# A change to a kernel

A Trainium2 kernel in Tile for eight cores. Each change is traced through the code before it is run; then its result is given, and at the end why.

## The inputs

From the reference program:

~~~python
kernel_name = 'mk_adaln_d1_jaxref_r8_1c12f7'
~~~

The reference program's inputs, by name, type and shape, before any split over the cores:

~~~text
L0_attn_hidden_states: bfloat16 [4, 512, 256]
L0_attn_Wq: bfloat16 [2048, 256]
L0_attn_bq: bfloat16 [2048]
L0_attn_Wk: bfloat16 [2048, 256]
L0_attn_bk: bfloat16 [2048]
L0_attn_Wv: bfloat16 [2048, 256]
L0_attn_bv: bfloat16 [2048]
L0_attn_Wo: bfloat16 [256, 2048]
L0_attn_bo: bfloat16 [256]
L0_ffn_W_fc: bfloat16 [1024, 256]
L0_ffn_W_proj: bfloat16 [256, 1024]
L0_c: bfloat16 [4, 256]
L0_wmod: bfloat16 [256, 1536]
~~~

## The kernel

This version passes the check below. Lines that stand in the diff are not repeated here, as marked.

~~~python
import numpy as np
import ml_dtypes
from concourse import mybir
import concourse.bass as bass
from concourse.libnrt import (
    PhysicalAddress,
    get_dma_mask_from_physical,
    logical_to_physical_core_id,
)
from concourse.masks import make_identity
F = mybir.dt.float32
B = mybir.dt.bfloat16
A = mybir.AluOpType
AF = mybir.ActivationFunctionType
X = mybir.AxisListType.X
# ... lines 16 to 22 stand in the diff
    return {
        "L0_attn_hidden_states": (bat, None, None),
        "L0_c": (bat, None),
        "L0_attn_Wq": ("hbm", None),
        "L0_attn_Wk": ("hbm", None),
        "L0_attn_Wv": ("hbm", None),
        "L0_attn_bq": ("hbm",),
        "L0_attn_bk": ("hbm",),
        "L0_attn_bv": ("hbm",),
        "L0_attn_Wo": (None, "hbm"),
        "L0_ffn_W_fc": (all8, None),
        "L0_ffn_W_proj": (None, all8),
    }
def _tables():
    d = np.arange(0, 128, 2, dtype=np.float32)
    inv = (1.0 / (np.float32(10000.0) ** (d / np.float32(128)))).astype(np.float32)
    fr = inv[:, None] * np.arange(512, dtype=np.float32)[None, :]
    cs = np.stack([np.cos(fr), np.sin(fr)], 1)
    cs = np.concatenate([cs, cs], 0).astype(ml_dtypes.bfloat16)
    sel = np.zeros((2, 128, 2), np.float32)
    sel[0, :, 0] = 1.0
    sel[1, :, 1] = 1.0
    return cs, sel
def kernel(tc, ins, outs):
    nc = tc.nc
    V, S, G, T = nc.vector, nc.scalar, nc.gpsimd, nc.tensor
    cs_np, sel_np = _tables()
    cs_d = nc.inline_tensor(cs_np, name="rope_tab")
    sel_d = nc.inline_tensor(sel_np, name="half_sel")
    x_d = ins["L0_attn_hidden_states"]
    Wq, Wk, Wv, Wo = (ins["L0_attn_W" + n] for n in "qkvo")
    bq, bk, bv, bo = (ins["L0_attn_b" + n] for n in "qkvo")
    Wfc, Wpj = ins["L0_ffn_W_fc"], ins["L0_ffn_W_proj"]
    c_d, wm_d = ins["L0_c"], ins["L0_wmod"]
# ... lines 57 to 74 stand in the diff
        wo = cp.tile([128, 2, 1024], B, name="wo")
# ... lines 76 to 91 stand in the diff
        nc.sync.dma_start(out=wk[:, 4:8], in_=wk_r[:, 4:8])
        wfc = cp.tile([128, 256], B, name="wfc")
# ... lines 94 to 192 stand in the diff
                V.tensor_tensor(t1[:].rearrange("p a b t -> p (a b) t"), r4, cs[:, 0:1].to_broadcast([128, 4, 512]), A.mult)
                V.tensor_tensor(t2[:].rearrange("p a b t -> p (a b) t"), r4, cs[:, 1:2].to_broadcast([128, 4, 512]), A.mult)
                V.tensor_tensor(qk[:, p, 0], t1[:, 0], t2[:, 1], A.subtract)
# ... lines 196 to 240 stand in the diff
                s4 = wp.tile([128, 4], F, name="s4", tag="s4")
                V.tensor_reduce(s4[:], src[n].rearrange("p (g e) -> p g e", g=4), X, A.add, apply_absolute_value=True)
                sb = wp.tile([128, 4], B, name="sb4", tag="sb4")
                V.tensor_scalar(sb[:], s4[:], 1.0 / 64.0, 1e-8, A.mult, A.max)
                th = wp.tile([128, 4], F, name="th", tag="th")
                V.tensor_scalar(th[:], sb[:], 0.501953125, None, A.mult)
                thn = wp.tile([128, 4], F, name="thn", tag="thn")
                V.tensor_scalar(thn[:], sb[:], -0.501953125, None, A.mult)
# ... lines 249 to 392 stand in the diff
~~~

## The check

Each version is built for the chip and then run in the instruction-level simulator with its race detector on. The run must end, and the outputs must be finite and agree with the reference within bounds. A version can fail by a data race, a semaphore race, a deadlock, NaN or inf, wrong values, a read of memory that it has not written, or a refusal by the build. The simulator fills memory that was never written with NaN and refuses most reads of bytes that still belong to an earlier tile. Tile gives a tile its slot at its first write; tiles of one tag take their slots in the order in which the code first writes them, while other ready work may be reordered; a deadlock over slots is found when the kernel is built.

## Change 1, to the kernel above

~~~diff
--- before.py
+++ after.py
@@ -16,7 +16,7 @@
 POOL = mybir.EngineType.Pool
 PSUM = bass.MemoryType.PSUM
 SC = 128.0 ** -0.5
-CHUNKS = [(3, 2), (1, 0)]
+CHUNKS = [(2, 3), (0, 1)]
 def input_shard_spec():
     all8 = ("core_a", "core_b", "hbm")
     bat = ("core_a", "core_b")
@@ -57,18 +57,26 @@
     with (
         tc.tile_pool(name="const", bufs=1) as cp,
         tc.tile_pool(name="work", bufs=2) as wp,
-        tc.tile_pool(name="psb", bufs=2, space=PSUM) as pb,
         tc.tile_pool(name="pss", bufs=2, space=PSUM) as pS,
-        tc.tile_pool(name="psp", bufs=1, space=PSUM) as pP,
+        tc.tile_pool(name="psp", bufs=2, space=PSUM) as pP,
         tc.tile_pool(name="psc", bufs=1, space=PSUM) as pC,
     ):
         x_sb = cp.tile([128, 4, 256], B, name="x_sb")
-        nc.sync.dma_start(out=x_sb[:], in_=x_d[0].rearrange("(c p) i -> p c i", p=128))
-        rows = cp.tile([26, 128], B, name="rows")
-        nc.scalar.dma_start(out=rows[24:26, :], in_=c_d[0].rearrange("(k d) -> k d", d=128))
+        x_r = x_d[0].rearrange("(c p) i -> p c i", p=128)
+        nc.sync.dma_start(out=x_sb[:, 0:2], in_=x_r[:, 0:2])
+        cT = cp.tile([128, 2], B, name="cT")
+        nc.scalar.dma_start(out=cT[:], in_=c_d[0].rearrange("(k p) -> p k", p=128), allow_slow_non_contiguous=True)
+        nc.sync.dma_start(out=x_sb[:, 2:4], in_=x_r[:, 2:4])
+        rows = cp.tile([24, 128], B, name="rows")
+        for r0, bb in ((0, bq), (8, bk)):
+            for two in range(2):
+                nc.gpsimd.dma_start(
+                    out=rows[r0 + 4 * two : r0 + 4 * two + 4, :].rearrange("p (h d) -> p h d", h=2),
+                    in_=bb[:].rearrange("(p h two d) -> two p h d", h=2, two=2, d=64)[two],
+                )
+        nc.gpsimd.dma_start(out=rows[16:24, :], in_=bv[:].rearrange("(h d) -> h d", d=128))
         wm = cp.tile([128, 2, 1536], B, name="wm")
         wm_r = wm_d[:, :].rearrange("(k p) j -> p k j", p=128)
-        nc.scalar.dma_start(out=wm[:, :, 0:512], in_=wm_r[:, :, 0:512])
         wq = cp.tile([128, 8, 256], B, name="wq")
         wk = cp.tile([128, 8, 256], B, name="wk")
         wv = cp.tile([128, 8, 256], B, name="wv")
@@ -76,16 +84,10 @@
         wq_r = Wq[:, :].rearrange("(h d) i -> d h i", d=128)
         wk_r = Wk[:, :].rearrange("(h d) i -> d h i", d=128)
         wv_r = Wv[:, :].rearrange("(h d) i -> d h i", d=128)
+        cs = cp.tile([128, 2, 512], B, name="cs")
         nc.sync.dma_start(out=wq[:, 0:4], in_=wq_r[:, 0:4])
-        nc.sync.dma_start(out=wk[:, 0:4], in_=wk_r[:, 0:4])
-        for r0, bb in ((0, bq), (8, bk)):
-            for two in range(2):
-                nc.scalar.dma_start(
-                    out=rows[r0 + 4 * two : r0 + 4 * two + 4, :].rearrange("p (h d) -> p h d", h=2),
-                    in_=bb[:].rearrange("(p h two d) -> two p h d", h=2, two=2, d=64)[two],
-                )
-        nc.scalar.dma_start(out=rows[16:24, :], in_=bv[:].rearrange("(h d) -> h d", d=128))
-        cs = cp.tile([128, 2, 512], B, name="cs")
+        nc.scalar.dma_start(out=wk[:, 0:4], in_=wk_r[:, 0:4])
+        nc.sync.dma_start(out=wm[:, :, 0:512], in_=wm_r[:, :, 0:512])
         nc.sync.dma_start(out=cs[:], in_=cs_d[:])
         nc.sync.dma_start(out=wv[:], in_=wv_r)
         nc.sync.dma_start(out=wq[:, 4:8], in_=wq_r[:, 4:8])
@@ -94,99 +96,73 @@
         wpj = cp.tile([128, 2, 128], B, name="wpj")
         nc.sync.dma_start(out=wfc[:], in_=Wfc[:, :])
         nc.sync.dma_start(out=wpj[:], in_=Wpj[:, :].rearrange("(k p) h -> p k h", p=128))
+        nc.sync.dma_start(out=wm[:, :, 512:1536], in_=wm_r[:, :, 512:1536])
         nc.sync.dma_start(out=wo[:], in_=Wo[:, :].rearrange("(k p) o -> p k o", p=128))
-        nc.sync.dma_start(out=wm[:, :, 512:1536], in_=wm_r[:, :, 512:1536])
         bo_b = cp.tile([128, 256], B, name="bo_b")
         nc.sync.dma_start(out=bo_b[:], in_=bo[:].rearrange("(o j) -> o j", o=1).to_broadcast([128, 256]))
         sel = cp.tile([128, 2], F, name="sel")
         pid = nc.sync.partition_id()
         nc.sync.dma_start(out=sel[:], in_=sel_d[bass.ds(pid % 2, 1)].rearrange("o p s -> p (o s)"))
+        hf = cp.tile([128, 4], F, name="hf")
+        G.memset(hf[:], -0.5)
         idt = cp.tile([128, 128], B, name="idt")
         make_identity(nc, idt[:])
         msk = cp.tile([128, 128], B, name="msk")
         G.memset(msk[:], 0.0)
         G.affine_select(out=msk[:], in_=msk[:], pattern=[[-1, 128]], compare_op=A.is_ge, fill=-1.0e9, base=0, channel_multiplier=1)
-        idf = cp.tile([128, 128], F, name="idf")
-        G.memset(idf[:], 0.0)
-        G.affine_select(out=idf[:], in_=idf[:], pattern=[[-1, 128]], compare_op=A.not_equal, fill=1.0, base=0, channel_multiplier=1)
-        hf = cp.tile([128, 4], F, name="hf")
-        G.memset(hf[:], -0.5)
         one1 = cp.tile([1, 128], B, name="one1")
         G.memset(one1[:], 1.0)
-        fin = cp.tile([128, 8, 2, 256], B, name="fin")
-        G.memset(fin[:].rearrange("p a b c -> p (a b c)"), 0.0)
         every = cp.tile([128, 8, 512], B, name="every")
         recv = cp.tile([128, 2, 256], B, name="recv")
+        fin = cp.tile([128, 2, 8, 256], B, name="fin")
         with tc.collective(replica_groups=[list(range(8))], shared_outs=[every[:], recv[:], fin[:]], sems=5) as cc:
             s_w, s_x, s_f = cc.sems[0], cc.sems[1:3], cc.sems[3:5]
+            ce = cp.tile([128, 2], F, name="ce")
+            sT = cp.tile([128, 2], B, name="sT")
+            S.activation(ce[:], cT[:], AF.Exp, scale=-1.0)
+            V.tensor_scalar(ce[:], ce[:], 1.0, None, A.add)
+            V.reciprocal(ce[:], ce[:])
+            V.tensor_tensor(sT[:], ce[:], cT[:], A.mult)
             st = cp.tile([128, 4, 6], F, name="st")
             mv = cp.tile([128, 4, 2], F, name="mv")
             rs = cp.tile([128, 4], F, name="rs")
             ve = cp.tile([128, 4], F, name="ve")
+            xn = cp.tile([128, 4, 256], B, name="xn")
             for c in range(4):
                 V.bn_stats(st[:, c], x_sb[:, c])
             for c in range(4):
                 V.bn_aggr(mv[:, c], st[:, c])
             V.tensor_scalar(ve[:], mv[:, :, 1], 1e-5, None, A.add)
             G.tensor_tensor(rs[:], ve[:], hf[:], A.pow)
-            xn = cp.tile([128, 4, 256], B, name="xn")
             for c in range(4):
                 V.tensor_scalar(xn[:, c], x_sb[:, c], mv[:, c, 0:1], rs[:, c : c + 1], A.subtract, A.mult)
-            rt_ps = pb.tile([128, 1024], B, name="rt_ps", tag="big")
-            T.transpose(rt_ps[:, 0:26], rows[:], idt[0:26, 0:26])
-            rT = cp.tile([128, 26], F, name="rT")
-            V.tensor_copy(rT[:], rt_ps[:, 0:26])
-            bqs = cp.tile([128, 8], F, name="bqs")
-            V.tensor_scalar(bqs[:], rT[:, 0:8], SC, None, A.mult)
-            ce = cp.tile([128, 2], F, name="ce")
-            S.activation(ce[:], rT[:, 24:26], AF.Exp, scale=-1.0)
-            V.tensor_scalar(ce[:], ce[:], 1.0, None, A.add)
-            V.reciprocal(ce[:], ce[:])
-            sT = cp.tile([128, 2], B, name="sT")
-            V.tensor_tensor(sT[:], ce[:], rT[:, 24:26], A.mult)
-            m_ps = pb.tile([128, 512], F, name="m_ps", tag="big")
-            for j in range(4):
-                for k in range(2):
-                    T.matmul(m_ps[:, j : j + 1], wm[:, k, 128 * j : 128 * j + 128], sT[:, k : k + 1], start=(k == 0), stop=(k == 1))
-            m1 = cp.tile([128, 4], F, name="m1")
-            V.tensor_copy(m1[:, 0:2], m_ps[:, 0:2])
-            V.tensor_scalar(m1[:, 2:4], m_ps[:, 2:4], 1.0, None, A.add)
-            hT = cp.tile([128, 2, 512], B, name="hT")
-            h_ps = pb.tile([128, 2, 512], B, name="h_ps", tag="big")
-            for c in range(4):
-                for k in range(2):
-                    T.transpose(h_ps[:, k, 128 * c : 128 * c + 128], xn[:, c, 128 * k : 128 * k + 128], idt[:])
-            V.tensor_scalar(hT[:, 0], h_ps[:, 0], m1[:, 2:3], m1[:, 0:1], A.mult, A.add)
-            S.activation(hT[:, 1], h_ps[:, 1], AF.Identity, bias=m1[:, 1:2], scale=m1[:, 3:4])
             wT = cp.tile([128, 4, 2, 2, 2, 2, 64], B, name="wT")
             wvT = cp.tile([128, 2, 1024], B, name="wvT")
             woT = cp.tile([128, 8, 256], B, name="woT")
             def wqk_T(p):
                 for wi, w in enumerate((wq, wk)):
-                    tp = pb.tile([128, 2, 2, 2, 64], B, name="tp", tag="big")
+                    tp = pP.tile([128, 2, 2, 2, 64], B, name="tp", tag="ptp")
                     for k in range(2):
                         for h in range(2):
                             T.transpose(tp[:, k, h].rearrange("p a b -> p (a b)"), w[:, 2 * p + h, 128 * k : 128 * k + 128], idt[:])
                     for k in range(2):
                         (S.copy if wi else V.tensor_copy)(wT[:, p, wi, k].rearrange("p two h d -> p h two d"), tp[:, k])
             def wv_T(half):
-                tp = pb.tile([128, 2, 4, 128], B, name="tp", tag="big")
+                tp = pP.tile([128, 2, 4, 128], B, name="tp", tag="ptp")
                 for k in range(2):
                     for h in range(4):
                         T.transpose(tp[:, k, h], wv[:, 4 * half + h, 128 * k : 128 * k + 128], idt[:])
-                V.tensor_copy(wvT[:, :, 512 * half : 512 * half + 512], tp[:].rearrange("p k h d -> p k (h d)"))
+                (S.copy if half else V.tensor_copy)(wvT[:, :, 512 * half : 512 * half + 512], tp[:].rearrange("p k h d -> p k (h d)"))
             qk = cp.tile([128, 4, 2, 2, 512], B, name="qk")
             def qkproj(p):
                 raw = wp.tile([128, 2, 2, 512], B, name="raw", tag="raw")
                 for two in range(2):
+                    ps = pS.tile([128, 2, 512], F, name="pj", tag="sp")
                     for wi in range(2):
-                        ps = pb.tile([128, 512], F, name="pj", tag="big")
                         for k in range(2):
-                            T.matmul(ps[:], wT[:, p, wi, k, two].rearrange("p h d -> p (h d)"), hT[:, k], start=(k == 0), stop=(k == 1))
-                        if wi == 0:
-                            S.activation(raw[:, two, 0], ps[:], AF.Identity, bias=bqs[:, 4 * two + p : 4 * two + p + 1], scale=SC)
-                        else:
-                            S.activation(raw[:, two, 1], ps[:], AF.Identity, bias=rT[:, 8 + 4 * two + p : 9 + 4 * two + p])
+                            T.matmul(ps[:, wi], wT[:, p, wi, k, two].rearrange("p h d -> p (h d)"), hT[:, k], start=(k == 0), stop=(k == 1))
+                    S.activation(raw[:, two, 0], ps[:, 0], AF.Identity, bias=bqs[:, 4 * two + p : 4 * two + p + 1], scale=SC)
+                    S.activation(raw[:, two, 1], ps[:, 1], AF.Identity, bias=rT[:, 8 + 4 * two + p : 9 + 4 * two + p])
                 t1 = wp.tile([128, 2, 2, 512], B, name="t1", tag="t1")
                 t2 = wp.tile([128, 2, 2, 512], B, name="t2", tag="t2")
                 r4 = raw[:].rearrange("p a b t -> p (a b) t")
@@ -196,45 +172,202 @@
                 V.tensor_tensor(qk[:, p, 1], t1[:, 1], t2[:, 0], A.add)
             v_sb = cp.tile([128, 4, 1024], B, name="v_sb")
             def vproj(c):
+                ps = pS.tile([128, 2, 512], F, name="pv", tag="sp")
                 for half in range(2):
-                    ps = pb.tile([128, 512], F, name="pv", tag="big")
                     for k in range(2):
-                        T.matmul(ps[:], hT[:, k, 128 * c : 128 * c + 128], wvT[:, k, 512 * half : 512 * half + 512], start=(k == 0), stop=(k == 1))
-                    S.copy(v_sb[:, c, 512 * half : 512 * half + 512], ps[:])
+                        T.matmul(ps[:, half], hT[:, k, 128 * c : 128 * c + 128], wvT[:, k, 512 * half : 512 * half + 512], start=(k == 0), stop=(k == 1))
+                S.copy(v_sb[:, c], ps[:].rearrange("p a b -> p (a b)"))
             wqk_T(0)
+            rt_ps = pP.tile([128, 1024], B, name="rt_ps", tag="ptp")
+            T.transpose(rt_ps[:, 0:24], rows[:], idt[0:24, 0:24])
+            rT = cp.tile([128, 24], F, name="rT")
+            V.tensor_copy(rT[:], rt_ps[:, 0:24])
+            bqs = cp.tile([128, 8], F, name="bqs")
+            V.tensor_scalar(bqs[:], rT[:, 0:8], SC, None, A.mult)
+            m_ps = pC.tile([128, 256], F, name="m_ps", tag="cx")
+            for j in range(4):
+                for k in range(2):
+                    T.matmul(m_ps[:, j : j + 1], wm[:, k, 128 * j : 128 * j + 128], sT[:, k : k + 1], start=(k == 0), stop=(k == 1))
+            m1 = cp.tile([128, 4], F, name="m1")
+            V.tensor_copy(m1[:, 0:2], m_ps[:, 0:2])
+            V.tensor_scalar(m1[:, 2:4], m_ps[:, 2:4], 1.0, None, A.add)
+            hT = cp.tile([128, 2, 512], B, name="hT")
+            h_ps = pP.tile([128, 2, 512], B, name="h_ps", tag="ptp")
+            for c in range(4):
+                for k in range(2):
+                    T.transpose(h_ps[:, k, 128 * c : 128 * c + 128], xn[:, c, 128 * k : 128 * k + 128], idt[:])
+            V.tensor_scalar(hT[:, 0], h_ps[:, 0], m1[:, 2:3], m1[:, 0:1], A.mult, A.add)
+            S.activation(hT[:, 1], h_ps[:, 1], AF.Identity, bias=m1[:, 1:2], scale=m1[:, 3:4])
+            items = [(3, 0, 1), (3, 1, 1), (3, 2, 1), (3, 3, 1), (2, 0, 1), (2, 1, 1), (2, 2, 1), (2, 3, 1), (1, 0, 2), (1, 2, 2), (0, 0, 4)]
+            state = {}
+            def scores(i):
+                j, p0, np_ = items[i]
+                w = 128 * (j + 1)
+                nh = 2 * np_
+                W = 512 // np_
+                sp = pS.tile([128, nh, W], F, name="sp", tag="sp")
+                for q in range(np_):
+                    p = p0 + q
+                    for two in range(2):
+                        for hh in range(2):
+                            b0 = 64 * hh
+                            T.matmul(sp[:, hh * np_ + q, 0:w], qk[b0 : b0 + 64, p, two, 0, 128 * j : 128 * j + 128], qk[b0 : b0 + 64, p, two, 1, 0:w], start=(two == 0), stop=False)
+                    for hh in range(2):
+                        T.matmul(sp[:, hh * np_ + q, 128 * j : w], idt[:], msk[:], start=False, stop=True)
+                nm = wp.tile([128, 8], F, name="nm", tag="nm", bufs=4)
+                V.tensor_reduce(nm[:, 0:nh], sp[:, :, 0:w], X, A.max, negate=True)
+                P = wp.tile([128, nh, W], B, name="P", tag="P", bufs=3)
+                Pn = wp.tile([128, nh, W], B, name="Pn", tag="Pn", bufs=3)
+                l = wp.tile([128, 8], F, name="l", tag="l", bufs=4)
+                for h in range(nh):
+                    S.activation(P[:, h, 0:w], sp[:, h, 0:w], AF.Exp, bias=nm[:, h : h + 1], accum_out=l[:, h : h + 1])
+                V.reciprocal(l[:, 0:nh], l[:, 0:nh])
+                G.tensor_tensor(Pn[:, :, 0:w], P[:, :, 0:w], l[:, 0:nh, None].to_broadcast([128, nh, w]), A.mult)
+                state[i] = Pn
+            def transp(i):
+                j, p0, np_ = items[i]
+                nh, nb = 2 * np_, j + 1
+                Pn = state[i]
+                tp = pP.tile([128, nh, 4 // np_, 128], B, name="ptp", tag="ptp")
+                for h in range(nh):
+                    for b in range(nb):
+                        T.transpose(tp[:, h, b], Pn[:, h, 128 * b : 128 * b + 128], idt[:])
+                PT = wp.tile([128, nh, 4 // np_, 128], B, name="PT", tag="PT", bufs=2)
+                V.tensor_copy(PT[:, :, 0:nb], tp[:, :, 0:nb])
+                state[i] = PT
+            def context(i):
+                j, p0, np_ = items[i]
+                nb = j + 1
+                PT = state[i]
+                if p0 == 0:
+                    op = pC.tile([128, 256], F, name="op", tag="op")
+                    state["op", j] = op
+                    T.matmul(op[:], one1[:], be[:], start=True, stop=False)
+                op = state["op", j]
+                for q0 in range(0, np_, 2):
+                    nq = min(2, np_)
+                    cx = pC.tile([128, 2 * nq, 128], F, name="cx", tag="cx")
+                    for q in range(nq):
+                        for hh in range(2):
+                            h = 2 * (p0 + q0 + q) + hh
+                            for b in range(nb):
+                                T.matmul(cx[:, 2 * q + hh], v_sb[:, b, 128 * h : 128 * h + 128], PT[:, hh * np_ + q0 + q, b], start=(b == 0), stop=(b == nb - 1))
+                    cxs = wp.tile([128, 2 * nq, 128], B, name="cxs", tag="cxs", bufs=3)
+                    S.copy(cxs[:], cx[:])
+                    for q in range(2 * nq):
+                        h = 2 * (p0 + q0) + q
+                        T.matmul(op[:], cxs[:, q], woT[:, h], start=False, stop=(h == 7))
+                if p0 + np_ == 4:
+                    finish_tile(j)
+            def finish_tile(j):
+                ci = 0 if j >= 2 else 1
+                ja, jb = CHUNKS[ci]
+                op = state["op", j]
+                base = bases[ci]
+                if j == jb:
+                    snd0 = wp.tile([128, 256], F, name="snd0", tag="snd0")
+                    state["snd0", ci] = snd0
+                    V.tensor_scalar(snd0[:], op[:], sel[:, 0:1], None, A.mult)
+                    V.scalar_tensor_tensor(base[:], op[:], sel[:, 1:2], base[:], A.mult, A.add)
+                    return
+                snd = wp.tile([128, 256], B, name="snd", tag="snd")
+                V.scalar_tensor_tensor(snd[:], op[:], sel[:, 1:2], state["snd0", ci][:], A.mult, A.add)
+                for arm in tc.SwitchCoreId([POOL], n=128):
+                    pa = arm.pa
+                    cc.remote_dma(recv[:, ci], snd[:], remote_sem=s_x[ci], pid=pa.pnc ^ 1, routing_id=pa.rid, dma_engine_mask=get_dma_mask_from_physical(pa.phys, pa.phys ^ 1))
+                cc.wait_inc(s_x[ci], 16, acquire=[recv[:, ci]])
+                V.scalar_tensor_tensor(base[:], op[:], sel[:, 0:1], base[:], A.mult, A.add)
+                x1 = wp.tile([128, 256], F, name="x1", tag="x1")
+                V.tensor_tensor(x1[:], base[:], recv[:, ci], A.add)
+                state["x1", ci] = x1
+            def ffn(ci):
+                x1 = state["x1", ci]
+                st2 = wp.tile([128, 6], F, name="st2", tag="st2")
+                mv2 = wp.tile([128, 2], F, name="mv2", tag="mv2")
+                ve2 = wp.tile([128, 2], F, name="ve2", tag="ve2")
+                V.bn_stats(st2[:], x1[:])
+                V.bn_aggr(mv2[:], st2[:])
+                V.tensor_scalar(ve2[:, 0:1], mv2[:, 1:2], 1e-5, None, A.add)
+                G.tensor_tensor(ve2[:, 1:2], ve2[:, 0:1], hf[:, 0:1], A.pow)
+                x2 = wp.tile([128, 256], B, name="x2", tag="x2")
+                V.tensor_scalar(x2[:], x1[:], mv2[:, 0:1], ve2[:, 1:2], A.subtract, A.mult)
+                hp = pP.tile([128, 2, 128], B, name="hp", tag="ptp")
+                for k in range(2):
+                    T.transpose(hp[:, k], x2[:, 128 * k : 128 * k + 128], idt[:])
+                h2 = wp.tile([128, 2, 128], B, name="h2", tag="h2")
+                V.tensor_scalar(h2[:, 0], hp[:, 0], m2[:, 2:3], m2[:, 0:1], A.mult, A.add)
+                S.activation(h2[:, 1], hp[:, 1], AF.Identity, bias=m2[:, 1:2], scale=m2[:, 3:4])
+                hq = wp.tile([128, 8, 128], B, name="hq", tag="hq")
+                up = pS.tile([128, 8, 128], F, name="up", tag="sp")
+                for half in range(2):
+                    for r in range(4 * half, 4 * half + 4):
+                        for k in range(2):
+                            T.matmul(up[:, r], every[:, r, 128 * k : 128 * k + 128], h2[:, k], start=(k == 0), stop=(k == 1))
+                    rl = wp.tile([128, 4, 128], B, name="rl", tag="rl")
+                    S.activation(rl[:], up[:, 4 * half : 4 * half + 4], AF.Relu)
+                    V.tensor_tensor(hq[:, 4 * half : 4 * half + 4], rl[:], rl[:], A.mult)
+                gp = pC.tile([128, 128], F, name="gp", tag="cx")
+                fo = pC.tile([128, 256], F, name="fo", tag="op")
+                for r in range(8):
+                    T.matmul(gp[:], hq[:, r], hq[:, r], start=(r == 0), stop=(r == 7))
+                for r in range(8):
+                    T.matmul(fo[:], hq[:, r], w2g[:, r], start=(r == 0), stop=(r == 7))
+                jk = wp.tile([128, 128], F, name="jk", tag="jk")
+                sq = wp.tile([128, 2], F, name="sq", tag="sq")
+                V.tensor_tensor(jk[:], gp[:], idt[:], A.mult)
+                V.reduce_sum(sq[:, 0:1], jk[:], axis=X)
+                V.tensor_scalar(sq[:, 0:1], sq[:, 0:1], 1.0 / 1024.0, 1.1920928955078125e-07, A.mult, A.add)
+                G.tensor_tensor(sq[:, 1:2], sq[:, 0:1], hf[:, 0:1], A.pow)
+                V.scalar_tensor_tensor(fin[:, ci, 0], fo[:], sq[:, 1:2], x1[:], A.mult, A.add)
+                for arm in tc.SwitchCoreId([POOL], n=512):
+                    pa, r = arm.pa, arm.logical % 8
+                    b0 = arm.logical % 128 - r
+                    phys = [logical_to_physical_core_id(b0 + q, arm.node_id_4, trn_type="TRN2") for q in range(8)]
+                    t0 = PhysicalAddress.from_phys(phys[0])
+                    if r:
+                        cc.remote_dma(fin[:, ci, r], fin[:, ci, 0], remote_sem=s_f[ci], pid=t0.pnc, routing_id=t0.rid, dma_engine_mask=get_dma_mask_from_physical(pa.phys, t0.phys))
+                    else:
+                        n = sum(bin(get_dma_mask_from_physical(q, t0.phys)).count("1") for q in phys[1:])
+                        cc.wait_inc(s_f[ci], n, acquire=[fin[:, ci]])
+                j0 = CHUNKS[ci][0]
+                o_r = outs[0].rearrange("b (c p) i -> p b c i", p=128)
+                f_r = fin[:, ci].rearrange("p (b h) i -> p b h i", h=2)
+                for h, eng in enumerate((nc.sync, nc.scalar)):
+                    eng.dma_start(out=o_r[:, :, j0 + h], in_=f_r[:, :, h])
+            qkproj(0)
             wqk_T(1)
-            qkproj(0)
+            qkproj(1)
             wv_T(0)
             wv_T(1)
-            qkproj(1)
-            wqk_T(2)
-            wqk_T(3)
             vproj(0)
             vproj(1)
+            scores(0)
+            wqk_T(2)
             qkproj(2)
             vproj(2)
             vproj(3)
+            scores(1)
+            wqk_T(3)
             qkproj(3)
             sTb = cp.tile([128, 2, 128], B, name="sTb")
             V.tensor_copy(sTb[:], sT[:, :, None].to_broadcast([128, 2, 128]))
-            g_ps = pb.tile([128, 512], F, name="g_ps", tag="big")
+            g_ps = pS.tile([128, 2, 512], F, name="g_ps", tag="sp")
             for gi, j0 in ((0, 512), (1, 1280)):
                 for k in range(2):
-                    T.matmul(g_ps[:, 256 * gi : 256 * gi + 256], sTb[:, k], wm[:, k, j0 : j0 + 256], start=(k == 0), stop=(k == 1))
+                    T.matmul(g_ps[:, 0, 256 * gi : 256 * gi + 256], sTb[:, k], wm[:, k, j0 : j0 + 256], start=(k == 0), stop=(k == 1))
+            for j in range(4):
+                for k in range(2):
+                    T.matmul(g_ps[:, 1, j : j + 1], wm[:, k, 768 + 128 * j : 768 + 128 * j + 128], sT[:, k : k + 1], start=(k == 0), stop=(k == 1))
+            gr = cp.tile([128, 512], F, name="gr")
             gm = cp.tile([128, 512], F, name="gm")
-            gs = cp.tile([128, 512], F, name="gs")
             gg = cp.tile([128, 2, 256], B, name="gg")
-            V.tensor_scalar(gs[:], g_ps[:], -1.0, None, A.mult)
-            V.scalar_tensor_tensor(gm[:], g_ps[:], 0.25, gs[:], A.max, A.max)
-            V.tensor_scalar(gs[:], g_ps[:], 0.0, 2.0, A.is_ge, A.mult)
-            V.scalar_tensor_tensor(gg[:].rearrange("p a b -> p (a b)"), gs[:], 1.0, gm[:], A.subtract, A.mult)
-            m2_ps = pb.tile([128, 512], F, name="m2_ps", tag="big")
-            for j in range(4):
-                for k in range(2):
-                    T.matmul(m2_ps[:, j : j + 1], wm[:, k, 768 + 128 * j : 768 + 128 * j + 128], sT[:, k : k + 1], start=(k == 0), stop=(k == 1))
             m2 = cp.tile([128, 4], F, name="m2")
-            V.tensor_copy(m2[:, 0:2], m2_ps[:, 0:2])
-            V.tensor_scalar(m2[:, 2:4], m2_ps[:, 2:4], 1.0, None, A.add)
+            V.tensor_copy(m2[:, 0:2], g_ps[:, 1, 0:2])
+            V.tensor_scalar(m2[:, 2:4], g_ps[:, 1, 2:4], 1.0, None, A.add)
+            S.activation(gr[:], g_ps[:, 0], AF.Copy, scale=-1.0)
+            V.scalar_tensor_tensor(gm[:], g_ps[:, 0], 0.25, gr[:], A.max, A.max)
+            V.tensor_scalar(gr[:], g_ps[:, 0], 0.0, 2.0, A.is_ge, A.mult)
+            V.scalar_tensor_tensor(gg[:].rearrange("p a b -> p (a b)"), gr[:], 1.0, gm[:], A.subtract, A.mult)
             tern = cp.tile([128, 2, 256], B, name="tern")
             src = [wfc[:], wpj[:].rearrange("p k h -> p (k h)")]
             for n in range(2):
@@ -249,144 +382,55 @@
                 pos = wp.tile([128, 256], B, name="pos", tag="pos")
                 neg = wp.tile([128, 256], B, name="neg", tag="neg")
                 w3 = src[n].rearrange("p (g e) -> p g e", g=4)
-                V.tensor_tensor(pos[:].rearrange("p (g e) -> p g e", g=4), w3, th[:, :, None].to_broadcast([128, 4, 64]), A.is_gt)
-                V.tensor_tensor(neg[:].rearrange("p (g e) -> p g e", g=4), w3, thn[:, :, None].to_broadcast([128, 4, 64]), A.is_lt)
-                V.tensor_tensor(pos[:], pos[:], neg[:], A.subtract)
-                V.tensor_tensor(tern[:, n].rearrange("p (g e) -> p g e", g=4), pos[:].rearrange("p (g e) -> p g e", g=4), sb[:, :, None].to_broadcast([128, 4, 64]), A.mult)
-            tt_ps = pb.tile([128, 4, 128], B, name="tt_ps", tag="big")
+                g4 = lambda t: t.rearrange("p (g e) -> p g e", g=4)
+                V.tensor_tensor(g4(pos[:]), w3, th[:, :, None].to_broadcast([128, 4, 64]), A.is_gt)
+                V.tensor_tensor(g4(neg[:]), w3, thn[:, :, None].to_broadcast([128, 4, 64]), A.is_lt)
+                G.tensor_tensor(pos[:], pos[:], neg[:], A.subtract)
+                G.tensor_tensor(g4(tern[:, n]), g4(pos[:]), sb[:, :, None].to_broadcast([128, 4, 64]), A.mult)
+            tt_ps = pP.tile([128, 4, 128], B, name="tt_ps", tag="ptp")
             for k in range(2):
                 T.transpose(tt_ps[:, k], tern[:, 0, 128 * k : 128 * k + 128], idt[:])
                 T.transpose(tt_ps[:, 2 + k], tern[:, 1, 128 * k : 128 * k + 128], idt[:])
             mine = cp.tile([128, 512], B, name="mine")
-            V.tensor_copy(mine[:], tt_ps[:].rearrange("p a b -> p (a b)"))
+            S.copy(mine[:], tt_ps[:].rearrange("p a b -> p (a b)"))
             inc = cc.remote_dma_broadcast_einops(every[:], mine[:], remote_sem=s_w, repeat="R p f -> S p R f")
             cc.wait_inc(s_w, inc, acquire=[every[:]])
             for hh in range(2):
-                tp = pb.tile([128, 4, 256], B, name="tp", tag="big")
+                tp = pP.tile([128, 4, 256], B, name="tp", tag="ptp")
                 for h in range(4):
                     for k in range(2):
                         T.transpose(tp[:, h, 128 * k : 128 * k + 128], wo[:, k, 128 * (4 * hh + h) : 128 * (4 * hh + h) + 128], idt[:])
                 V.tensor_tensor(woT[:, 4 * hh : 4 * hh + 4], tp[:], gg[:, 0:1].to_broadcast([128, 4, 256]), A.mult)
             bvb = cp.tile([128, 8], B, name="bvb")
             V.tensor_copy(bvb[:], rT[:, 16:24])
-            be_ps = pb.tile([128, 512], F, name="be_ps", tag="big")
+            be_ps = pC.tile([128, 256], F, name="be_ps", tag="cx")
             for h in range(8):
                 T.matmul(be_ps[0:1, 0:256], bvb[:, h : h + 1], woT[:, h], start=(h == 0), stop=(h == 7))
             be = cp.tile([1, 256], B, name="be")
             V.tensor_copy(be[:], be_ps[0:1, 0:256])
             gbo = cp.tile([128, 256], F, name="gbo")
-            V.tensor_tensor(gbo[:], gg[:, 0], bo_b[:], A.mult)
-            def attn_tile(j):
-                w = 128 * (j + 1)
-                op = pC.tile([128, 256], F, name="op", tag="op")
-                T.matmul(op[:], one1[:], be[:], start=True, stop=False)
-                for p in range(4):
-                    sp = pS.tile([128, 2, 512], F, name="sp", tag="sp")
-                    for two in range(2):
-                        for hh in range(2):
-                            b0 = 64 * hh
-                            T.matmul(sp[:, hh, 0:w], qk[b0 : b0 + 64, p, two, 0, 128 * j : 128 * j + 128], qk[b0 : b0 + 64, p, two, 1, 0:w], start=(two == 0), stop=False)
-                    for hh in range(2):
-                        T.matmul(sp[:, hh, 128 * j : w], idt[:], msk[:], start=False, stop=True)
-                    nm = wp.tile([128, 2], F, name="nm", tag="nm", bufs=4)
-                    V.tensor_reduce(nm[:], sp[:, :, 0:w], X, A.max, negate=True)
-                    P = wp.tile([128, 2, 512], B, name="P", tag="P", bufs=3)
-                    l = wp.tile([128, 2], F, name="l", tag="l", bufs=4)
-                    for hh in range(2):
-                        S.activation(P[:, hh, 0:w], sp[:, hh, 0:w], AF.Exp, bias=nm[:, hh : hh + 1], accum_out=l[:, hh : hh + 1])
-                    V.reciprocal(l[:], l[:])
-                    for hh in range(2):
-                        V.tensor_scalar(P[:, hh, 0:w], P[:, hh, 0:w], l[:, hh : hh + 1], None, A.mult)
-                    tp = pP.tile([128, 2, 4, 128], B, name="ptp", tag="ptp")
-                    for hh in range(2):
-                        for b in range(j + 1):
-                            T.transpose(tp[:, hh, b], P[:, hh, 128 * b : 128 * b + 128], idt[:])
-                    PT = wp.tile([128, 2, 4, 128], B, name="PT", tag="PT", bufs=3)
-                    V.tensor_copy(PT[:, :, 0 : j + 1], tp[:, :, 0 : j + 1])
-                    cx = pb.tile([128, 2, 128], F, name="cx", tag="big")
-                    for hh in range(2):
-                        h = 2 * p + hh
-                        for b in range(j + 1):
-                            T.matmul(cx[:, hh], v_sb[:, b, 128 * h : 128 * h + 128], PT[:, hh, b], start=(b == 0), stop=(b == j))
-                    cxs = wp.tile([128, 2, 128], B, name="cxs", tag="cxs", bufs=3)
-                    S.copy(cxs[:], cx[:])
-                    for hh in range(2):
-                        T.matmul(op[:], cxs[:, hh], woT[:, 2 * p + hh], start=False, stop=(p == 3 and hh == 1))
-                return op
-            def ffn(ci, x1):
-                st2 = wp.tile([128, 6], F, name="st2", tag="st2")
-                mv2 = wp.tile([128, 2], F, name="mv2", tag="mv2")
-                ve2 = wp.tile([128, 2], F, name="ve2", tag="ve2")
-                V.bn_stats(st2[:], x1[:])
-                V.bn_aggr(mv2[:], st2[:])
-                V.tensor_scalar(ve2[:, 0:1], mv2[:, 1:2], 1e-5, None, A.add)
-                G.tensor_tensor(ve2[:, 1:2], ve2[:, 0:1], hf[:, 0:1], A.pow)
-                x2 = wp.tile([128, 256], B, name="x2", tag="x2")
-                V.tensor_scalar(x2[:], x1[:], mv2[:, 0:1], ve2[:, 1:2], A.subtract, A.mult)
-                hp = pb.tile([128, 2, 128], B, name="hp", tag="big")
-                for k in range(2):
-                    T.transpose(hp[:, k], x2[:, 128 * k : 128 * k + 128], idt[:])
-                h2 = wp.tile([128, 2, 128], B, name="h2", tag="h2")
-                for k in range(2):
-                    V.tensor_scalar(h2[:, k], hp[:, k], m2[:, 2 + k : 3 + k], m2[:, k : k + 1], A.mult, A.add)
-                hq = wp.tile([128, 8, 128], B, name="hq", tag="hq")
-                for half in range(2):
-                    up = pb.tile([128, 4, 128], F, name="up", tag="big")
-                    for r in range(4):
-                        for k in range(2):
-                            T.matmul(up[:, r], every[:, 4 * half + r, 128 * k : 128 * k + 128], h2[:, k], start=(k == 0), stop=(k == 1))
-                    rl = wp.tile([128, 4, 128], B, name="rl", tag="rl")
-                    S.activation(rl[:], up[:], AF.Relu)
-                    V.tensor_tensor(hq[:, 4 * half : 4 * half + 4], rl[:], rl[:], A.mult)
-                gp = pb.tile([128, 128], F, name="gp", tag="big")
-                for r in range(8):
-                    T.matmul(gp[:], hq[:, r], hq[:, r], start=(r == 0), stop=(r == 7))
-                fo = pb.tile([128, 256], F, name="fo", tag="big")
-                for r in range(8):
-                    T.matmul(fo[:], hq[:, r], every[:, r, 256:512], start=(r == 0), stop=(r == 7))
-                jk = wp.tile([128, 128], F, name="jk", tag="jk")
-                sq = wp.tile([128, 2], F, name="sq", tag="sq")
-                V.tensor_tensor(jk[:], gp[:], idf[:], A.mult)
-                V.reduce_sum(sq[:, 0:1], jk[:], axis=X)
-                V.tensor_scalar(sq[:, 0:1], sq[:, 0:1], 1.0 / 1024.0, 1.1920928955078125e-07, A.mult, A.add)
-                G.tensor_tensor(sq[:, 1:2], sq[:, 0:1], hf[:, 0:1], A.pow)
-                t = wp.tile([128, 256], F, name="tt", tag="tt")
-                V.scalar_tensor_tensor(t[:], fo[:], sq[:, 1:2], gg[:, 1], A.mult, A.mult)
-                y = wp.tile([128, 256], B, name="y", tag="y")
-                V.tensor_tensor(y[:], t[:], x1[:], A.add)
-                return y
-            o_r = outs[0].rearrange("b (c p) i -> p b c i", p=128)
+            G.tensor_tensor(gbo[:], gg[:, 0], bo_b[:], A.mult)
+            bases = []
             for ci, (ja, jb) in enumerate(CHUNKS):
-                base = wp.tile([128, 256], F, name="base", tag="base")
-                V.scalar_tensor_tensor(base[:], x_sb[:, ja], sel[:, 0:1], gbo[:], A.mult, A.add)
-                V.scalar_tensor_tensor(base[:], x_sb[:, jb], sel[:, 1:2], base[:], A.mult, A.add)
-                opa = attn_tile(ja)
-                snd0 = wp.tile([128, 256], F, name="snd0", tag="snd0")
-                V.tensor_scalar(snd0[:], opa[:], sel[:, 1:2], None, A.mult)
-                V.scalar_tensor_tensor(base[:], opa[:], sel[:, 0:1], base[:], A.mult, A.add)
-                opb = attn_tile(jb)
-                snd = wp.tile([128, 256], B, name="snd", tag="snd")
-                V.scalar_tensor_tensor(snd[:], opb[:], sel[:, 0:1], snd0[:], A.mult, A.add)
-                for arm in tc.SwitchCoreId([POOL], n=128):
-                    pa = arm.pa
-                    cc.remote_dma(recv[:, ci], snd[:], remote_sem=s_x[ci], pid=pa.pnc ^ 1, routing_id=pa.rid, dma_engine_mask=get_dma_mask_from_physical(pa.phys, pa.phys ^ 1))
-                cc.wait_inc(s_x[ci], 16, acquire=[recv[:, ci]])
-                V.scalar_tensor_tensor(base[:], opb[:], sel[:, 1:2], base[:], A.mult, A.add)
-                x1 = wp.tile([128, 256], F, name="x1", tag="x1")
-                V.tensor_tensor(x1[:], base[:], recv[:, ci], A.add)
-                y = ffn(ci, x1)
-                for arm in tc.SwitchCoreId([POOL], n=512):
-                    pa, r = arm.pa, arm.logical % 8
-                    b0 = arm.logical % 128 - r
-                    phys = [logical_to_physical_core_id(b0 + q, arm.node_id_4, trn_type="TRN2") for q in range(8)]
-                    t0 = PhysicalAddress.from_phys(phys[0])
-                    if r:
-                        cc.remote_dma(fin[:, r, ci], y[:], remote_sem=s_f[ci], pid=t0.pnc, routing_id=t0.rid, dma_engine_mask=get_dma_mask_from_physical(pa.phys, t0.phys))
-                    else:
-                        n = sum(bin(get_dma_mask_from_physical(q, t0.phys)).count("1") for q in phys[1:])
-                        cc.wait_inc(s_f[ci], n, acquire=[fin[:, :, ci]])
-                nc.scalar.dma_start(out=o_r[:, 0, ja], in_=y[:])
-                nc.sync.dma_start(out=o_r[:, 0, jb], in_=fin[:, 1, ci])
-                f_r = fin[:].rearrange("p (b h) c i -> p b h c i", h=2)
-                nc.sync.dma_start(out=o_r[:, 1:4, ja], in_=f_r[:, 1:4, 0, ci])
-                nc.sync.dma_start(out=o_r[:, 1:4, jb], in_=f_r[:, 1:4, 1, ci])
+                base = cp.tile([128, 256], F, name=f"base{ci}")
+                tmp = wp.tile([128, 256], F, name="tmp", tag="tmp")
+                G.tensor_tensor(base[:], x_sb[:, ja], sel[:, 0:1].to_broadcast([128, 256]), A.mult)
+                G.tensor_tensor(tmp[:], x_sb[:, jb], sel[:, 1:2].to_broadcast([128, 256]), A.mult)
+                G.tensor_tensor(base[:], base[:], tmp[:], A.add)
+                G.tensor_tensor(base[:], base[:], gbo[:], A.add)
+                bases.append(base)
+            G.memset(fin[:, :, 1:8], 0.0)
+            w2g = cp.tile([128, 8, 256], B, name="w2g")
+            n = len(items)
+            transp(0)
+            for i in range(n):
+                if i + 2 < n:
+                    scores(i + 2)
+                if i + 1 < n:
+                    transp(i + 1)
+                if i == 5:
+                    G.tensor_tensor(w2g[:], every[:, :, 256:512], gg[:, 1:2].to_broadcast([128, 8, 256]), A.mult)
+                context(i)
+                if i == 8:
+                    ffn(0)
+            ffn(1)
~~~

### Trace

1. Hunks in order.
 - `CHUNKS` becomes `[(2, 3), (0, 1)]`.
 - Pools: `psb` goes; `psp` gets two buffers.
 - Loads: `x_sb` is split, `cT` is new, `rows` shrinks to 24, and DMAs move between queues.
 - Constants: `idf` goes, `hf` moves up, and `fin` becomes `[128, 2, 8, 256]` with its memset removed from before the collective.
 - Projections use tags `ptp`, `sp` and `cx`.
 - Attention becomes `scores`, `transp`, `context`, `finish_tile` over eleven items. `ffn` uses `w2g` and writes `fin[:, ci, 0]`.
 - Gates and ternary work move partly to S and G.
 - The tail has bases, `G.memset(fin[:, :, 1:8], 0.0)`, `w2g` and the pipelined loop.

2. PSUM space. Tag `sp` is 1024 fp32 = 4 KiB, two banks, two buffers: 4 banks. Tag `ptp` is at most 1024 bf16 = 2 KiB, two buffers: 2 banks. `cx` and `op` take one bank each. The total is 8 of 8. SBUF growth is small (mainly `Pn` and `w2g`), with `g_ps`-side temporaries near their old size, so no sum is needed.

3. Loads and small inputs. `cT[p,k] = c[128k+p]`, the same as the old transposed rows 24 and 25. `sT` is written by `V.tensor_tensor(sT[:], ce[:], cT[:], A.mult)` before `m_ps`. `rT` columns 0:24 still serve `bqs`, the k bias and `bvb`. `hf` is set before `rs`. Names close.

4. Do the accumulation groups in `scores` clear one another? For np_=1, `hh` picks the bank (512 fp32 each). For item 8, (1,0,2), W=256 and the index `hh * np_ + q` gives hh=0 → 0,1 in bank 0 and hh=1 → 2,3 in bank 1. For q=0, starts hit 0 and 2, the second half adds, and the mask matmul closes both before q=1 starts 1 and 3. For item 10, W=128, indices 0–3 lie in bank 0 and 4–7 in bank 1. Within each bank only one group is open, as the Trainium skill's PSUM page requires when every group begins with a clearing matmul. The K=64 row tiles hh=0 and hh=1 also write separate banks. Closed.

5. Context indices. For item 10, q0=0 and 2, nq=2; `cx` is `[128, 4, 128]`, one bank. `PT[:, hh * np_ + q0 + q, b]` matches the score index, and h = 2(q0+q)+hh agrees with `woT[:, 2*(p0+q0)+q]`. `cx` groups run one after another, while `op` sits in another bank with its clearing matmul `T.matmul(op[:], one1[:], be[:], start=True, stop=False)`. The last add has h=7. Closed.

6. Does tag `op` with one buffer deadlock? First-write order is op(3), op(2), op(1) at context(8), fo(0), op(0), fo(1). fo(0) is coded before context(9), the last user of op(1). What does context(9) need? PT(9), made by transp(9) at i=8 before `ffn(0)`; a `cx` slot, which gp(0) holds only until `jk` is computed; and cxs with three buffers. gp(0) needs `hq`, and that needs `up`, whose slot follows scores(10), already coded at i=8. None of these needs fo(0). PE work of context(9) is ready and may pass the blocked fo(0); finish_tile(1) then reads op(1) into `snd0` and `base`, which frees the slot. The SwitchCoreId block in `ffn(0)` runs on Pool and context(9) has no Pool instruction. No cycle follows from the printed lines, though the path relies on the reordering.

7. Other tags. `Pn` with three buffers: Pn(3) at i=1 needs transp(0), coded before the loop. `PT` with two: PT(2) at i=1 follows context(0). `ptp`: hp(0) precedes transp(10) and needs only x1(0), a pairwise exchange whose sends do not depend on receives. Closed.

8. Exchange values. With sel0=1 on even cores, j=3=jb gives `snd0 = op*sel0`, sent by even and kept by odd; j=2=ja adds `op*sel1` to the send and keeps `op*sel0`. Even cores finish tile ja, odd ones jb. Row r = 2b+h, so `f_r[:, :, h]` goes to chunk j0+h. Correct. `w2g` folds in the gate; the `fin` line applies `sq` and adds x1, which is the old formula.

9. Operands. Every G operand is in SBUF, among them `P`, `l`, `pos`, `tern`, `gg`, `bo_b`, `every`, `x_sb`, `sel`. Each V instruction has at most one PSUM tensor input: `gp` with `idt`, `fo` with `x1`, `g_ps` with `gr`. `m2` reads bank 1 of `g_ps` and the gate reads bank 0. Closed.

10. Who writes `fin`? Every core's output DMA reads all eight rows, so non-zero cores need the zeros. On core 0, rows 1–7 are also written by peers: `cc.remote_dma(fin[:, ci, r], fin[:, ci, 0], remote_sem=s_f[ci], ...)`. Formerly the zeroing stood before `with tc.collective(...)`, so entry into the collective could vouch for it to peers. Now `G.memset(fin[:, :, 1:8], 0.0)` stands inside, after the bases. What orders core 0's memset before the write from, say, core 5?

11. Chain for core 5, chunk 0. Its send follows its `fin[:, 0, 0]`, which follows `every` (one wait on `s_w`) and `recv` from core 4. From core 0 it receives only the `mine` broadcast, issued before the memset in the code and needing nothing from `fin`. Core 0's `s_x` send goes only to core 1. So core 1 may gain an order through core 0's later Pool work, but cores 2–7 gain none. Core 0's `wait_inc(s_f[ci], n, acquire=[fin[:, ci]])` orders the landed data before later local reads; it says nothing back to the senders. The engines being independent, a late core 0 can zero rows already delivered, losing output as well.

12. Could a readiness signal cover it? The r=0 arm prints only the wait, and no later signal from core 0 to seven peers appears. A signal at entry would cover accesses before entry, and the memset is no longer among them. The implementation of `cc` is not printed, so an automatic later signal cannot be fully excluded. `recv` and `every` have no local writer inside and do not share this problem; row 0 has no remote writer.

13. Weighing. Slots, groups, formulas and engine operands close. The memset of `fin[:, :, 1:8]` against the remote writes of cores 2–7 has no order in the printed code on any schedule, even when the timing is favourable, since the peers write late. A race detector would meet that pair before any wrong value. The slot order of fo(0) behind op(1) is the lesser risk. The forecast is a data race on core 0's `fin`.

Verdict before the run: it fails with a data race (chance of passing: 34 in 100).

### Result

The version passed the check.

## Why change 1 passed

A near version was refused by the build:

~~~text
AssertionError: tensor_tensor on nc.gpsimd: is_gt with in0 dt.bfloat16, in1 dt.float32 and out dt.bfloat16 has no Pool-engine datapath: with a floating-point out the Pool engine runs only pow, or add, subtract and mult on floating-point inputs (neuron-cc: NCC_IBIR766 "the Pool engine only supports pow/add/subtract/mult for float TensorTensor", or NCC_IXCG966 / NCC_IXCG083 when in0 is a 32- or 64-bit integer); use nc.vector.tensor_tensor
~~~

From that version to this one:

~~~diff
--- before.py
+++ after.py
@@ -332,6 +332,7 @@
                 j0 = CHUNKS[ci][0]
                 o_r = outs[0].rearrange("b (c p) i -> p b c i", p=128)
-                nc.sync.dma_start(out=o_r[:, 0:2, j0 : j0 + 2], in_=fin[:, ci, 0:4].rearrange("p (b h) i -> p b h i", h=2))
-                nc.scalar.dma_start(out=o_r[:, 2:4, j0 : j0 + 2], in_=fin[:, ci, 4:8].rearrange("p (b h) i -> p b h i", h=2))
+                f_r = fin[:, ci].rearrange("p (b h) i -> p b h i", h=2)
+                for h, eng in enumerate((nc.sync, nc.scalar)):
+                    eng.dma_start(out=o_r[:, :, j0 + h], in_=f_r[:, :, h])
             qkproj(0)
             wqk_T(1)
@@ -383,6 +384,6 @@
                 w3 = src[n].rearrange("p (g e) -> p g e", g=4)
                 g4 = lambda t: t.rearrange("p (g e) -> p g e", g=4)
-                G.tensor_tensor(g4(pos[:]), w3, th[:, :, None].to_broadcast([128, 4, 64]), A.is_gt)
-                G.tensor_tensor(g4(neg[:]), w3, thn[:, :, None].to_broadcast([128, 4, 64]), A.is_lt)
+                V.tensor_tensor(g4(pos[:]), w3, th[:, :, None].to_broadcast([128, 4, 64]), A.is_gt)
+                V.tensor_tensor(g4(neg[:]), w3, thn[:, :, None].to_broadcast([128, 4, 64]), A.is_lt)
                 G.tensor_tensor(pos[:], pos[:], neg[:], A.subtract)
                 G.tensor_tensor(g4(tern[:, n]), g4(pos[:]), sb[:, :, None].to_broadcast([128, 4, 64]), A.mult)
~~~

The place that could most easily break is the ternary block, where work moves to the Pool engine. The two comparisons stay on Vector: `V.tensor_tensor(g4(pos[:]), w3, th[:, :, None].to_broadcast([128, 4, 64]), A.is_gt)` and its `A.is_lt` twin. Only the subtract and the multiply go to `G`.

The near version issued both comparisons from `G`. Its message names `is_gt` with `in0` bf16, `in1` fp32 and `out` bf16, the dtypes of `w3`, `th` and `pos`. The deciding rule comes from that message: with a floating-point output Pool runs only `pow`, or add, subtract and mult on floating-point inputs. The other new `G.tensor_tensor` lines use only `A.mult`, `A.add`, `A.subtract` and `A.pow`, on float tiles in SBUF.

The output DMA lines that also differ play no part in the message.

The moved `G.memset(fin[:, :, 1:8], 0.0)` still precedes every `cc.remote_dma(fin[:, ci, r], ...)` in the code. The detector reported no race there. The peers' sends to `fin` follow `every`, so they wait for core 0's `mine` broadcast; the memset needs nothing computed in the block, so it may be issued ahead of that broadcast, which then likely orders it; the schedule is not printed.

On a chip. No chip run of this version is shown, and a pass in the simulator leaves that open.

The trace in hindsight. Steps 11 and 13 went wrong. Step 11 counted only data transfers and concluded "cores 2–7 gain none". It took the `mine` broadcast to be issued before the memset because it is coded before it, while other ready work may be reordered. The memset is coded before both `ffn` sends, on the tracked buffer `fin`, which is listed in `shared_outs`. That order should have prompted the question of which send or signal is issued after it. Step 12 raised the signal and could not exclude it, then step 13 set it aside and forecast a data race.

Step 11 was right that `wait_inc` tells senders nothing: it makes this core's later accesses of the `acquire` buffers wait.

Step 9 tested Pool operands for memory only. It never tested operation and dtype, so it missed the near version's limit; the comparisons remaining on `V` were printed.

Step 6's second risk, `fo` behind `op`, closes: the build accepted it, and `context(9)` needs nothing from `fo`.

To carry over. When elementwise work moves to Pool, check operation and dtype of each moved line as well as its memory. When the local clearing of a remote destination moves inside a collective, ask which send or signal issued after it the writers wait for before calling the remote write unordered.
